# A change to a kernel

A Trainium2 kernel in raw Bass. Each change is traced through the code before it is run; then its result is given, and at the end why.

## The inputs

The reference program's inputs, by name, type and shape:

~~~text
x: float32 [2, 1024, 2048]
ctx_4096: float32 [2, 2048, 2048]
L0_xattn_x1_scale: float32 [1]
L0_xattn_x1_zp: float32 [1]
L0_xattn_x2_scale: float32 [1]
L0_xattn_x2_zp: float32 [1]
L0_ffn_codebooks: float32 [32, 128, 64]
L0_ffn_bias: float32 [2048]
L0_ffn_ln_weight: float32 [32]
L0_ffn_codes: int32 [32, 2048]
L0_ffn_centroids: int32 [32, 32]
~~~

## The kernel

This version passes the check below.

~~~python
from contextlib import ExitStack
import numpy as np
import concourse.bass as bass
from concourse import mybir
ALU = mybir.AluOpType
ACT = mybir.ActivationFunctionType
AX = mybir.AxisListType
F32 = mybir.dt.float32
F16 = mybir.dt.float16
U8 = mybir.dt.uint8
I32 = mybir.dt.int32
P = 128
NB = 512
EPS = 1e-5
X_SCALE = 256.0
W_TOP = 2.0 ** 14
TINY = 2.0 ** -100
def wait(engine, semaphore, value):
    if not (isinstance(value, int) and value <= 0):
        engine.wait_ge(semaphore, value)
class Tile:
    def __init__(self, t, half=None, odd=None):
        self.t = t
        self.half = t // 2 if half is None else half
        self.odd = t % 2 if odd is None else odd
def xattn_ffn(nc, x, ctx, s1, z1, s2, z2, codebooks, bias, lnw, codes, centroids, out):
    B, S, D = x.shape
    K, N = ctx.shape[1], ctx.shape[2]
    C, J, SUB = codebooks.shape
    O = codes.shape[1]
    NCL = centroids.shape[1]
    T = B * S // P
    TB = T // B
    KP = K // (2 * P)
    KT = D // P
    OB = O // NB
    G = KT // 4
    assert (T, TB, KP, KT, OB, N, D, K, J, SUB, C) == (16, 8, 8, 16, 4, 2048, 2048, 2048, P, 64, 32)
    x_v = x.rearrange("b s d -> (b s) d").rearrange("(t p) d -> t p d", p=P)
    out_v = out.rearrange("b s d -> (b s) d").rearrange("(t p) d -> t p d", p=P)
    ctx_v = [ctx[b].rearrange("(k p e) (h n) -> k h p e n", p=P, e=2, h=2) for b in range(B)]
    x1_dram = nc.dram_tensor("x1_spill", [T, P, D], F32).ap()
    xT_dram = nc.dram_tensor("x2T_spill", [T + 1, P, D], F32).ap()
    codes_dram = nc.dram_tensor("codes_u8", [OB, C, NB], U8).ap()
    cent_dram = nc.dram_tensor("centroids_u8", [C, NCL], U8).ap()
    with ExitStack() as es:
        def sb(name, shape, dt):
            return es.enter_context(nc.sbuf_tensor(name, shape, dt))
        def sem(name):
            return es.enter_context(nc.semaphore(name))
        r_big = sb("r_big", [P, 3 * KT * 2 * NB], F16)
        r_x = sb("r_x", [P, 2 * D], F32)
        r_x1 = sb("r_x1", [P, D], F32)
        r_x2 = sb("r_x2", [P, D], F32)
        r_xT = sb("r_xT", [P, 2 * D], F16)
        r_ctx = sb("r_ctx", [P, 2 * 2 * N // 2], F32)
        r_q1T = sb("r_q1T", [P, 2 * K], F16)
        w0 = sb("w0", [P, KT, 2, NB], F16)
        q1 = sb("q1", [P, K], U8)
        cbh = sb("cbh", [P, C, SUB], F16)
        cbl = sb("cbl", [P, C, SUB], F16)
        id16 = sb("id16", [P, P], F16)
        id32 = sb("id32", [P, P], F32)
        cw = sb("cw", [P, KT, 2 * NCL], F16)
        scores = sb("scores", [P, T, NCL], F32)
        score_lo = sb("score_lo", [P, NCL], F32)
        tmask = sb("tmask", [P, T], F32)
        cmask = sb("cmask", [P, NCL], F32)
        lnw_b = sb("lnw_b", [P, NCL], F32)
        stats1 = sb("stats1", [P, 4, 6], F32)
        stats2 = sb("stats2", [P, 4, 6], F32)
        sv = sb("sv", [P, 32], F32)
        q2 = r_big[:, 0:KP * 2 * N].rearrange("p (k e n) -> p k e n", k=KP, e=2)
        c8 = r_big[:, KP * 2 * N:].bitcast(U8).rearrange("p (k e n) -> p k e n", k=KP, e=2)
        codes0 = r_big[:, 6 * 2 * N:8 * 2 * N].bitcast(U8)[:, 0:C * NB]
        xt = [r_x[:, 0:D], r_x[:, D:2 * D]]
        x1 = r_x1[:, :]
        x2 = r_x2[:, :]
        xT = r_xT[:, :].rearrange("p (v k t) -> p v k t", v=2, k=KT)
        stage = [r_ctx[:, h * N:(h + 1) * N].rearrange("p (e n) -> p e n", e=2) for h in range(2)]
        q1T = [r_q1T[:, h * K:(h + 1) * K] for h in range(2)]
        cb32 = r_x1[:, :].rearrange("p (c s) -> p c s", c=C)
        codes32 = r_xT[0:C, :].bitcast(I32)
        cent32 = r_ctx[0:C, 0:NCL].bitcast(I32)
        codes8 = r_q1T[0:C, K:K + O // 2].bitcast(U8)
        cent8 = stats2[0:C, :, :].rearrange("p a b -> p (a b)").bitcast(U8)[:, 0:NCL]
        cent8_b = scores[:, :, :].rearrange("p a b -> p (a b)").bitcast(U8)[:, 0:C * NCL]
        cent_hot = r_q1T[:, K + O // 2:K + O // 2 + C * NCL]
        hot0 = [r_x2[:, h * NB:(h + 1) * NB].bitcast(F16) for h in range(2)]
        w123 = r_big[:, :].rearrange("p (w n) -> p w n", n=2 * NB)
        xo = [r_x[:, h * 3 * NB:(h + 1) * 3 * NB] for h in range(2)]
        y_u = r_x[:, 6 * NB:7 * NB]
        y_v = r_x[:, 7 * NB:8 * NB]
        bias_b = r_x1[:, :]
        xTin = [r_ctx[:, h * D:(h + 1) * D].bitcast(F16).rearrange("p (v k t) -> p v k t", v=2, k=KT)
                for h in range(2)]
        hot = [r_q1T[:, h * 2 * NB:(h + 1) * 2 * NB] for h in range(2)]
        code_g = [r_xT[:, h * D:(h + 1) * D].bitcast(U8) for h in range(2)]
        sm = [r_x2[:, h * T * NCL:(h + 1) * T * NCL].rearrange("p (t k) -> p t k", t=T) for h in range(3)]
        sm_col = [r_x2[:, 3 * T * NCL + h * T:3 * T * NCL + (h + 1) * T] for h in range(4)]
        def col(i, n=1):
            return sv[:, i:i + n]
        s1_c, s2_c, z1_c, z2_c = col(0), col(1), col(2), col(3)
        rs, ss, nz1, nz2 = col(4, 2), col(6), col(7), col(8)
        rs_pm, xs_pm = col(9, 2), col(11, 2)
        eps_c, mhalf, lane = col(13), col(14), col(15)
        wmax, wscale, winv = col(16), col(17), col(18)
        mv1, mv2 = col(19, 2), col(21, 2)
        v1, r1, ab1 = col(23), col(24), col(25, 3)
        v2, r2, ab2 = col(28), col(29), sb("ab2", [P, 3], F32)[:, :]
        t1, fence = col(30), col(31)
        credits = sb("credits", [P, 4], F32)
        wpow = sb("wpow", [P, 2], F32)
        half_c = sb("half_c", [P, T], F32)
        ps = es.enter_context(nc.psum_tensor("ps", [P, 8, NB], F32))
        q_ps = ps[:, 4, :].bitcast(F16).rearrange("p (k t) -> p k t", k=KP)
        x_ps = [ps[:, 5, :], ps[:, 6, :]]
        s_ps = ps[:, 7, :]
        cw_ps = ps[:, 0:2, :].rearrange("p a b -> p (a b)").rearrange("p (k n) -> p k n", k=KT)
        w_ps = [ps[:, 4:6, :], ps[:, 6:8, :]]
        consts_loaded = sem("consts_loaded")
        cb_loaded = sem("cb_loaded")
        codes_loaded = sem("codes_loaded")
        cent_loaded = sem("cent_loaded")
        codes8_ready = sem("codes8_ready")
        cent8_ready = sem("cent8_ready")
        codes_stored = sem("codes_stored")
        cent_stored = sem("cent_stored")
        codes0_loaded = sem("codes0_loaded")
        cent_b_loaded = sem("cent_b_loaded")
        pool_consts = sem("pool_consts")
        ids_cleared = sem("ids_cleared")
        id32_ready = sem("id32_ready")
        id16_ready = sem("id16_ready")
        scalars = sem("scalars_ready")
        w_abs = sem("w_absmax")
        w_all = sem("w_absmax_all")
        w_scaled = sem("w_scale_steps")
        cbh_ready = sem("cbh_ready")
        cbl_ready = sem("cbl_ready")
        cent_hot_ready = sem("cent_hot_ready")
        cw_done = sem("cw_done")
        cw_ready = sem("cw_ready")
        hot0_ready = sem("hot0_ready")
        w0_built = sem("w0_built")
        w0_dve = sem("w0_drained_dve")
        w0_act = sem("w0_drained_act")
        x_loaded = [sem("x_loaded_even"), sem("x_loaded_odd")]
        ctx_loaded = [sem("ctx_loaded_left"), sem("ctx_loaded_right")]
        c8_ready = sem("c8_ready")
        q2_act = sem("q2_by_act")
        q2_dve = sem("q2_by_dve")
        q2_used = sem("q2_used")
        st1_done = sem("stats1_done")
        mv1_ready = sem("mv1_ready")
        ln1_var, ln1_rstd, ln1_scale, ln1_prod, ln1_ready = [
            sem(f"ln1_{n}") for n in ("var", "rstd", "scale", "prod", "ready")]
        st2_done = sem("stats2_done")
        mv2_ready = sem("mv2_ready")
        ln2_var, ln2_rstd, ln2_scale, ln2_ready = [sem(f"ln2_{n}") for n in ("var", "rstd", "scale", "ready")]
        q1_ready = sem("q1_ready")
        q1_turned = sem("q1_turned")
        q1T_ready = sem("q1T_ready")
        main_done = sem("main_done")
        x1_written = sem("x1_written")
        x1_stored = sem("x1_stored")
        x2_ready = sem("x2_ready")
        x2_turned = sem("x2_turned")
        hi_ready = sem("hi_ready")
        lo_ready = sem("lo_ready")
        xT_stored = sem("xT_stored")
        score_done = sem("score_done")
        score_lo_out = sem("score_lo_out")
        score_kept = sem("score_kept")
        soft = sem("softmax_steps")
        soft_var = sem("softmax_var")
        soft_rstd = sem("softmax_rstd")
        soft_shifted = sem("softmax_shifted")
        soft_exp = sem("softmax_exp")
        masks_part = sem("masks_part")
        masks_ready = sem("masks_ready")
        bias_loaded = sem("bias_loaded")
        group_loaded = [sem("code_group_even"), sem("code_group_odd")]
        hot_ready = sem("hot_ready")
        w_built = sem("w_built")
        w_drained = sem("w_drained")
        xT_loaded = [sem("xT_loaded_even"), sem("xT_loaded_odd")]
        xo_loaded = [sem("xo_loaded_even"), sem("xo_loaded_odd")]
        y_done = sem("y_done")
        y_biased = sem("y_biased")
        y_early = sem("y_biased_first_tiles")
        y_masked = sem("y_masked")
        out_ready = sem("out_ready")
        out_stored = [sem("out_stored_even"), sem("out_stored_odd")]
        block = es.enter_context(nc.Block())
        CHUNKS = [[0, 1, 2], [3, 4, 5], [6, 7, 8], [9, 10, 11], [12, 13], [14, 15], [], []]
        def q2_by_dve(k, h):
            return h == 0 or k >= 6
        def walk(engine, tile, first, last):
            pairs = (last - first + 1) // 2
            with engine.Fori(0, pairs) as i:
                tile(Tile(i * 2 + first, i + first // 2, first % 2))
                tile(Tile(i * 2 + (first + 1), i + (first + 1) // 2, (first + 1) % 2))
        @block.sync
        def _(sp):
            def load_x(t, h):
                cols = slice(h * D // 2, (h + 1) * D // 2)
                sp.dma_start(xt[t.odd][:, cols], x_v[t.t][:, cols]).then_inc(x_loaded[t.odd], 16)
            def load_ctx(b, k, h):
                wait(sp, c8_ready, (b * KP + k - 1) * 2 + h + 1)
                sp.dma_start(stage[h], ctx_v[b][k, h]).then_inc(ctx_loaded[h], 16)
            load_x(Tile(0), 0)
            load_x(Tile(0), 1)
            for c, src in ((s1_c, s1), (s2_c, s2), (z1_c, z1), (z2_c, z2), (lnw_b[:, :], lnw)):
                sp.dma_start(c, src.partition_broadcast(P)).then_inc(consts_loaded, 16)
            sp.dma_start(codes32, codes).then_inc(codes_loaded, 16)
            sp.dma_start(cent32, centroids).then_inc(cent_loaded, 16)
            sp.dma_start(cb32, codebooks.rearrange("c j s -> j c s")).then_inc(cb_loaded, 16)
            sp.wait_ge(codes8_ready, 1)
            sp.dma_start(codes_dram.rearrange("b c n -> c b n"),
                         codes8.rearrange("c (b n) -> c b n", b=OB)).then_inc(codes_stored, 16)
            sp.wait_ge(cent8_ready, 1)
            sp.dma_start(cent_dram, cent8).then_inc(cent_stored, 16)
            load_ctx(0, 0, 0)
            load_ctx(0, 0, 1)
            sp.wait_ge(cent_stored, 16)
            sp.dma_start(cent8_b, cent_dram.rearrange("c k -> (c k)").partition_broadcast(P)).then_inc(cent_b_loaded, 16)
            sp.wait_ge(codes_stored, 16)
            sp.dma_start(codes0, codes_dram[0].rearrange("c n -> (c n)").partition_broadcast(P)).then_inc(codes0_loaded, 16)
            for k in range(1, KP):
                load_ctx(0, k, 0)
                load_ctx(0, k, 1)
                if k == 3:
                    load_x(Tile(1), 0)
                    load_x(Tile(1), 1)
            def tile(t, more_ctx=False, more_x=True):
                if more_ctx:
                    load_ctx(1, t.t, 0)
                    load_ctx(1, t.t, 1)
                for h in range(2):
                    sp.wait_ge(x1_written, t.t * 4 + (2 * h + 2))
                    if more_x:
                        load_x(Tile(t.t + 2, t.half + 1, t.odd), h)
                    cols = slice(h * D // 2, (h + 1) * D // 2)
                    sp.dma_start(x1_dram[t.t][:, cols], x1[:, cols]).then_inc(x1_stored, 16)
                    if h == 0 and not (isinstance(t.t, int) and t.t == 0):
                        store_xT(t, -1)
            def load_xT(t):
                sp.dma_start(r_ctx[:, t.odd * D:(t.odd + 1) * D], xT_dram[t.t + 1]).then_inc(xT_loaded[t.odd], 16)
            def store_xT(t, d):
                sp.wait_ge(lo_ready, (t.t + d) * 4 + 4)
                sp.dma_start(xT_dram[t.t + (d + 1)], r_xT[:, :].bitcast(F32)).then_inc(xT_stored, 16)
            tile(Tile(0), more_ctx=True)
            walk(sp, lambda t: tile(t, more_ctx=True), 1, 6)
            tile(Tile(7), more_ctx=True)
            tile(Tile(8))
            walk(sp, lambda t: tile(t), 9, 12)
            tile(Tile(13))
            sp.wait_ge(c8_ready, 2 * KP * B)
            sp.wait_ge(xT_stored, 16 * 13)
            load_xT(Tile(0))
            load_xT(Tile(1))
            tile(Tile(14), more_x=False)
            tile(Tile(15), more_x=False)
            store_xT(Tile(15), 0)
            sp.wait_ge(x1_stored, 32 * T)
            sp.wait_ge(x2_ready, T)
            sp.dma_start(bias_b, bias.partition_broadcast(P)).then_inc(bias_loaded, 16)
            sp.wait_ge(xT_stored, 16 * T)
            sp.wait_ge(score_done, T)
            def load_codes(g):
                odd = g.odd
                wait(sp, hot_ready, (g.t - 1) * 4)
                sp.dma_start(code_g[odd], codes_dram.rearrange("b (g c) n -> (b g) (c n)", c=8)[g.t + 4]
                             .partition_broadcast(P)).then_inc(group_loaded[odd], 16)
            def load_x1(t, stored, blocks):
                wait(sp, out_stored[t.odd], stored)
                sp.dma_start(xo[t.odd][:, 0:len(blocks) * NB],
                             x1_dram[t.t][:, blocks[0] * NB:(blocks[-1] + 1) * NB]).then_inc(xo_loaded[t.odd], 16)
            def step2(t, products, stored, blocks, group=None):
                if group is not None:
                    load_codes(group)
                sp.wait_ge(y_done, products)
                load_xT(t)
                load_x1(t, stored, blocks)
            def store(t, n_out, blocks):
                for n, ob in enumerate(blocks):
                    sp.wait_ge(out_ready, n_out + n + 1)
                    sp.dma_start(out_v[t.t][:, ob * NB:(ob + 1) * NB], xo[t.odd][:, n * NB:(n + 1) * NB]).then_inc(out_stored[t.odd], 16)
            load_codes(Tile(0))
            load_codes(Tile(1))
            load_x1(Tile(0), 0, [0])
            load_x1(Tile(1), 0, [0])
            sp.wait_ge(y_done, 1)
            load_xT(Tile(2))
            sp.wait_ge(y_done, 2)
            load_xT(Tile(3))
            for t in (2, 3):
                store(Tile(t - 2), t - 2, [0])
                load_x1(Tile(t), 16, [0])
            store(Tile(2), 2, [0])
            with sp.Fori(0, 5) as i:
                for j in range(2):
                    t = Tile(i * 2 + (4 + j), i + 2, j)
                    step2(t, t.t - 1, t.half * 16, [0], group=Tile(i * 2 + (2 + j), 0, j))
                    store(Tile(t.t - 1, 0, 1 - t.odd), t.t - 1, [0])
            for t in (14, 15):
                step2(Tile(t), t - 1, (t // 2) * 16, [0])
                store(Tile(t - 1), t - 1, [0])
            blocks = [1, 2, 3]
            step2(Tile(0), T - 1, 16 * 8, blocks)
            store(Tile(15), 15, [0])
            step2(Tile(1), T, 16 * 8, blocks)
            store(Tile(0), T, blocks)
            with sp.Fori(0, 7) as i:
                for j in range(2):
                    t = Tile(i * 2 + (2 + j), i + 1, j)
                    step2(t, t.t * 3 + (T - 3), t.half * 48 + 128, blocks)
                    store(Tile(t.t - 1, 0, 1 - t.odd), t.t * 3 + (T - 3), blocks)
            store(Tile(15), T + 45, blocks)
            for s in out_stored:
                sp.wait_ge(s, 16 * 8 * 4)
        @block.gpsimd
        def _(pool):
            nc.gpsimd.memset(id32[:, :], 0.0).then_inc(ids_cleared, 1)
            nc.gpsimd.memset(eps_c, EPS)
            nc.gpsimd.memset(mhalf, -0.5)
            nc.gpsimd.memset(half_c[:, :], -0.5)
            nc.gpsimd.memset(xs_pm[:, 0:1], X_SCALE)
            nc.gpsimd.memset(xs_pm[:, 1:2], -X_SCALE)
            nc.gpsimd.iota(lane, [[0, 1]], base=0, channel_multiplier=1,
                           allow_small_or_imprecise_dtypes=True).then_inc(pool_consts, 1)
            pool.wait_ge(ids_cleared, 1)
            nc.gpsimd.affine_select(out=id32[:, :], in_=id32[:, :], compare_op=ALU.not_equal, fill=1.0, base=0,
                                    pattern=[[-1, P]], channel_multiplier=1).then_inc(id32_ready, 1)
            pool.wait_ge(pool_consts, 1)
            def ln1(t):
                pool.wait_ge(mv1_ready, t.t + 1)
                nc.gpsimd.tensor_tensor(v1, mv1[:, 1:2], eps_c, ALU.add).then_inc(ln1_var, 1)
                pool.wait_ge(ln1_var, t.t + 1)
                nc.gpsimd.tensor_tensor(r1, v1, mhalf, ALU.pow).then_inc(ln1_rstd, 1)
                pool.wait_ge(ln1_rstd, t.t + 1)
                wait(pool, q1_ready, t.t)
                nc.gpsimd.tensor_tensor(ab1[:, 0:2], r1.to_broadcast([P, 2]), rs_pm, ALU.mult).then_inc(ln1_scale, 1)
                pool.wait_ge(ln1_scale, t.t + 1)
                nc.gpsimd.tensor_tensor(t1, mv1[:, 0:1], ab1[:, 1:2], ALU.mult).then_inc(ln1_prod, 1)
                pool.wait_ge(ln1_prod, t.t + 1)
                nc.gpsimd.tensor_tensor(ab1[:, 2:3], t1, z1_c, ALU.add).then_inc(ln1_ready, 1)
            def ln2(t):
                pool.wait_ge(mv2_ready, t.t + 1)
                nc.gpsimd.tensor_tensor(v2, mv2[:, 1:2], eps_c, ALU.add).then_inc(ln2_var, 1)
                pool.wait_ge(ln2_var, t.t + 1)
                nc.gpsimd.tensor_tensor(r2, v2, mhalf, ALU.pow).then_inc(ln2_rstd, 1)
                pool.wait_ge(ln2_rstd, t.t + 1)
                wait(pool, x2_ready, t.t)
                nc.gpsimd.tensor_tensor(ab2[:, 0:2], r2.to_broadcast([P, 2]), xs_pm, ALU.mult).then_inc(ln2_scale, 1)
                pool.wait_ge(ln2_scale, t.t + 1)
                nc.gpsimd.tensor_tensor(ab2[:, 2:3], mv2[:, 0:1], ab2[:, 1:2], ALU.mult).then_inc(ln2_ready, 1)
            pool.wait_ge(scalars, 4)
            ln1(Tile(0))
            pool.wait_ge(w_abs, 1)
            nc.gpsimd.partition_all_reduce(wmax, wpow[:, 0:1], P, bass.bass_isa.ReduceOp.max).then_inc(w_all, 1)
            def tile(t):
                ln1(Tile(t.t + 1))
                ln2(t)
            ln1(Tile(1))
            ln2(Tile(0))
            walk(pool, tile, 1, 6)
            tile(Tile(7))
            tile(Tile(8))
            walk(pool, tile, 9, 14)
            ln2(Tile(15))
            pool.wait_ge(soft_var, 1)
            nc.gpsimd.tensor_tensor(sm_col[2], sm_col[1], half_c[:, :], ALU.pow).then_inc(soft_rstd, 1)
            pool.wait_ge(masks_part, 1)
            nc.gpsimd.partition_all_reduce(cmask[:, :], lnw_b[:, :], P, bass.bass_isa.ReduceOp.max).then_inc(masks_ready, 1)
        @block.scalar
        def _(act):
            def quantise(t):
                act.wait_ge(x_loaded[t.odd], t.half * 32 + 32)
                act.wait_ge(ln1_ready, t.t + 1)
                wait(act, q1_turned, t.t)
                nc.scalar.activation(q1[:, :], xt[t.odd], ACT.Identity, bias=ab1[:, 2:3],
                                     scale=ab1[:, 0:1]).then_inc(q1_ready, 1)
            def drain_q1T(t):
                act.wait_ge(q1_turned, t.t + 1)
                wait(act, main_done, t.t * 4 - 4)
                nc.scalar.activation(q1T[t.odd], ps[:, 4, :].bitcast(U8), ACT.Identity, bias=nz1).then_inc(q1T_ready, 1)
            def normalise(t):
                act.wait_ge(ln2_ready, t.t + 1)
                nc.scalar.activation(x2, x1, ACT.Identity, bias=ab2[:, 2:3], scale=ab2[:, 0:1]).then_inc(x2_ready, 1)
            def drain_hi(t, g):
                act.wait_ge(x2_turned, t.t * 4 + (g + 1))
                if g == 0:
                    wait(act, xT_stored, t.t * 16)
                nc.scalar.activation(xT[:, 0, 4 * g:4 * g + 4, :], x_ps[g % 2].rearrange("p (k t) -> p k t", k=4),
                                     ACT.Copy).then_inc(hi_ready, 1)
            def widen(b, k, h):
                act.wait_ge(c8_ready, (b * KP + k) * 2 + h + 1)
                if b == 0 and k == 6 and h == 0:
                    act.wait_ge(hot0_ready, KT)
                if b == 1:
                    act.wait_ge(main_done, 4 * TB) if k == KP - 1 else act.wait_ge(q2_used, k + 1)
                cols = slice(h * N // 2, (h + 1) * N // 2)
                nc.scalar.activation(q2[:, k, :, cols], c8[:, k, :, cols], ACT.Identity, bias=nz2).then_inc(q2_act, 1)
            act.wait_ge(id32_ready, 1)
            nc.scalar.activation(id16[:, :], id32[:, :], ACT.Copy).then_inc(id16_ready, 1)
            act.wait_ge(scalars, 4)
            quantise(Tile(0))
            act.wait_ge(cbl_ready, 1)
            drain_q1T(Tile(0))
            act.wait_ge(cw_done, 1)
            nc.scalar.activation(cw[:, :, :], cw_ps, ACT.Copy).then_inc(cw_ready, 1)
            for k in range(KP):
                widen(0, k, 0)
                widen(0, k, 1)
                for w in CHUNKS[k]:
                    if w % 2:
                        act.wait_ge(w0_built, w + 1)
                        nc.scalar.activation(w0[:, w, :, :], w_ps[1], ACT.Copy).then_inc(w0_act, 1)
                if k == 5:
                    quantise(Tile(1))
                if k == 6:
                    act.wait_ge(codes_stored, 16)
                    act.wait_ge(cw_done, 1)
                    drain_q1T(Tile(1))
            def tile(t, last=False):
                before = Tile(t.t - 1, None if isinstance(t.t, int) else 0, 1 - t.odd)
                normalise(before)
                drain_hi(before, 0)
                drain_hi(before, 1)
                if not last:
                    quantise(Tile(t.t + 1, t.half + t.odd, 1 - t.odd))
                drain_hi(before, 2)
                drain_hi(before, 3)
                if not last:
                    drain_q1T(Tile(t.t + 1, t.half + t.odd, 1 - t.odd))
            tile(Tile(1))
            walk(act, tile, 2, 5)
            tile(Tile(6))
            mine = [(k, h) for k in range(KP) for h in range(2) if not q2_by_dve(k, h)]
            normalise(Tile(6))
            widen(1, *mine[0])
            drain_hi(Tile(6), 0)
            drain_hi(Tile(6), 1)
            widen(1, *mine[1])
            quantise(Tile(8))
            widen(1, *mine[2])
            drain_hi(Tile(6), 2)
            drain_hi(Tile(6), 3)
            widen(1, *mine[3])
            drain_q1T(Tile(8))
            widen(1, *mine[4])
            widen(1, *mine[5])
            tile(Tile(8))
            walk(act, tile, 9, 14)
            tile(Tile(15), last=True)
            normalise(Tile(15))
            for g in range(G):
                drain_hi(Tile(15), g)
            act.wait_ge(soft_shifted, 1)
            nc.scalar.activation(sm[0], sm[1], ACT.Exp).then_inc(soft_exp, 1)
        @block.tensor
        def _(pe):
            def turn_q1(t):
                pe.wait_ge(q1_ready, t.t + 1)
                wait(pe, q1T_ready, t.t)
                pairs = q1[:, :].bitcast(F16)
                for k in range(KP):
                    mm = pe.transpose(q_ps[:, k, :], pairs[:, k * P:(k + 1) * P], id16[:, :])
                mm.then_inc(q1_turned, 1)
            def turn_x2(t, g):
                if g == 0:
                    pe.wait_ge(x2_ready, t.t + 1)
                if g >= 2:
                    pe.wait_ge(lo_ready, t.t * 4 + (g - 1))
                for k in range(4):
                    mm = pe.transpose(x_ps[g % 2][:, k * P:(k + 1) * P],
                                      x2[:, (4 * g + k) * P:(4 * g + k + 1) * P], id32[:, :])
                mm.then_inc(x2_turned, 1)
            def score(t):
                pe.wait_ge(lo_ready, t.t * 4 + 4)
                for k in range(KT):
                    pe.matmul(s_ps[:, 0:2 * NCL], xT[:, 0, k, :], cw[:, k, :], start=(k == 0), stop=False)
                for k in range(KT):
                    mm = pe.matmul(s_ps[:, 0:NCL], xT[:, 1, k, :], cw[:, k, 0:NCL], start=False, stop=(k == KT - 1))
                mm.then_inc(score_done, 1)
            def product(t, k, e, n):
                lhs = q1T[t.odd].rearrange("p (k t e) -> p k t e", k=KP, e=2)
                return pe.matmul(ps[:, n, :], lhs[:, k, :, e], q2[:, k, e, n * NB:(n + 1) * NB],
                                 start=(k == 0 and e == 0), stop=(k == KP - 1 and e == 1))
            def tile(t, last=False):
                before = Tile(t.t - 1, 0, 1 - t.odd)
                pe.wait_ge(q1T_ready, t.t + 1)
                for n in range(4):
                    wait(pe, x1_written, t.t * 4 + (n - 3))
                    for k in range(KP):
                        if (n, k) == (1, 5):
                            turn_x2(before, 0)
                            turn_x2(before, 1)
                        if (n, k) == (2, 4):
                            turn_x2(before, 2)
                            turn_x2(before, 3)
                        if (n, k) == (3, 2) and not last:
                            turn_q1(Tile(t.t + 1, 0, 1 - t.odd))
                        if (n, k) == (3, 6):
                            score(before)
                        for e in range(2):
                            mm = product(t, k, e, n)
                    mm.then_inc(main_done, 1)
            def tile_by_pairs(t, between, ready):
                pe.wait_ge(q1T_ready, t.t + 1)
                for k in range(KP):
                    between(k)
                    for h in range(2):
                        ready(k, h)
                        for e in range(2):
                            for n in (2 * h, 2 * h + 1):
                                if k == 0 and e == 0:
                                    wait(pe, x1_written, t.t * 4 + (n - 3))
                                mm = product(t, k, e, n)
                                if k == KP - 1 and e == 1:
                                    mm.then_inc(main_done, 1)
                    if t.t == TB - 1 and k < KP - 1:
                        mm.then_inc(q2_used, 1)
            def build(w, c, banks, one_hot, signal):
                for v, cb in ((0, cbh), (1, cbl)):
                    for e in range(2):
                        mm = pe.matmul(banks[e * SUB:(e + 1) * SUB, v, :], cb[:, 2 * c + e, :],
                                       one_hot[:, e * NB:(e + 1) * NB], start=True, stop=True)
                mm.then_inc(signal, 1)
            pe.wait_ge(id16_ready, 1)
            turn_q1(Tile(0))
            pe.wait_ge(cbh_ready, 1)
            pe.wait_ge(cbl_ready, 1)
            pe.wait_ge(cent_hot_ready, 1)
            for k in range(KT):
                for v, cb in ((0, cbh), (1, cbl)):
                    for e in range(2):
                        mm = pe.matmul(cw_ps[e * SUB:(e + 1) * SUB, k, v * NCL:(v + 1) * NCL], cb[:, 2 * k + e, :],
                                       cent_hot[:, (2 * k + e) * NCL:(2 * k + e + 1) * NCL], start=True, stop=True,
                                       skip_group_check=True)
            mm.then_inc(cw_done, 1)
            def between_0(k):
                for w in CHUNKS[k]:
                    pe.wait_ge(hot0_ready, w + 1)
                    if w == 0:
                        pe.wait_ge(q1T_ready, 1)
                    if w >= 2:
                        pe.wait_ge(w0_act if w % 2 else w0_dve, w // 2)
                    build(w, w, w_ps[w % 2], hot0[w % 2], w0_built)
                if k == 0:
                    pe.wait_ge(cw_ready, 1)
                if k == KP - 1:
                    pe.wait_ge(w0_dve, KT // 2)
                    pe.wait_ge(w0_act, KT // 2)
                    turn_q1(Tile(1))
            tile_by_pairs(Tile(0), between_0, lambda k, h: pe.wait_ge(q2_act, 2 * k + h + 1))
            walk(pe, tile, 1, 6)
            def between_7(k):
                if k == 4:
                    turn_x2(Tile(6), 0)
                    turn_x2(Tile(6), 1)
                if k == 6:
                    turn_x2(Tile(6), 2)
                    turn_x2(Tile(6), 3)
                if k == 7:
                    turn_q1(Tile(8))
            tile_by_pairs(Tile(7), between_7, lambda k, h: None)
            score(Tile(6))
            def between_8(k):
                if k == 4:
                    turn_x2(Tile(7), 0)
                    turn_x2(Tile(7), 1)
                if k == 6:
                    turn_x2(Tile(7), 2)
                    turn_x2(Tile(7), 3)
                if k == 7:
                    turn_q1(Tile(9))
            def ready_8(k, h):
                all_ = [(a, b) for a in range(k + 1) for b in range(2) if (a, b) <= (k, h)]
                if q2_by_dve(k, h):
                    pe.wait_ge(q2_dve, sum(q2_by_dve(*a) for a in all_))
                else:
                    pe.wait_ge(q2_act, 2 * KP + sum(not q2_by_dve(*a) for a in all_))
            tile_by_pairs(Tile(8), between_8, ready_8)
            score(Tile(7))
            walk(pe, tile, 9, 14)
            tile(Tile(15), last=True)
            def y_block(xin, w, bank, before_k=None):
                for k in range(KT):
                    if before_k is not None:
                        before_k(k)
                    pe.matmul(ps[:, bank, :], xin[:, 0, k, :], w(k, 0), start=(k == 0), stop=False)
                    pe.matmul(ps[:, bank, :], xin[:, 0, k, :], w(k, 1), start=False, stop=False)
                    mm = pe.matmul(ps[:, bank, :], xin[:, 1, k, :], w(k, 0), start=False, stop=(k == KT - 1))
                mm.then_inc(y_done, 1)
            def w0_part(k, v):
                return w0[:, k, v, :]
            def last_of_phase1(k):
                if k == 8:
                    turn_x2(Tile(15), 0)
                    turn_x2(Tile(15), 1)
                if k == 11:
                    turn_x2(Tile(15), 2)
                    turn_x2(Tile(15), 3)
                if k == 14:
                    score(Tile(15))
            pe.wait_ge(xT_loaded[0], 16)
            pe.wait_ge(x1_written, 4 * T - 1)
            y_block(xTin[0], w0_part, 2, last_of_phase1)
            pe.wait_ge(xT_loaded[1], 16)
            pe.wait_ge(x1_written, 4 * T)
            y_block(xTin[1], w0_part, 3)
            pe.wait_ge(score_kept, T)
            with pe.Fori(0, 3) as i:
                for j in range(4):
                    t = Tile(i * 4 + (2 + j), i * 2 + (2 + j) // 2, j % 2)
                    pe.wait_ge(xT_loaded[t.odd], t.half * 16 + 16)
                    pe.wait_ge(y_biased, t.t - 1)
                    def between(k, i=i, j=j):
                        if k < 6 or k % 3:
                            return
                        c = k // 3 - 2
                        pe.wait_ge(hot_ready, i * 16 + (4 * j + c + 1))
                        pe.wait_ge(w_drained, i * 16 + (4 * j + c + 1))
                        build(None, 4 * j + c, w_ps[c % 2], hot[c % 2], w_built)
                    y_block(xTin[t.odd], w0_part, t.odd, between)
            for t in (Tile(14), Tile(15)):
                pe.wait_ge(xT_loaded[t.odd], 16 * 8)
                pe.wait_ge(y_biased, t.t - 1)
                y_block(xTin[t.odd], w0_part, t.odd)
            pe.wait_ge(w_drained, 2 + 3 * KT)
            with pe.Fori(0, T // 2) as i:
                for j in range(2):
                    pe.wait_ge(xT_loaded[j], i * 16 + 16 * 9)
                    for n in range(3):
                        m = 3 * j + n
                        pe.wait_ge(y_biased, i * 6 + (T + m - 1))
                        y_block(xTin[j], lambda k, v, n=n: w123[:, n * KT + k, v * NB:(v + 1) * NB], m % 2)
        @block.vector
        def _(dve):
            def bn1(t):
                dve.wait_ge(x_loaded[t.odd], t.half * 32 + 32)
                for n in range(4):
                    bn = nc.vector.bn_stats(stats1[:, n, :], xt[t.odd][:, n * NB:(n + 1) * NB])
                bn.then_inc(st1_done, 1)
                dve.wait_ge(st1_done, t.t + 1)
                nc.vector.memset(fence, 0.0)
                nc.vector.bn_aggr(mv1, stats1[:, :, :]).then_inc(mv1_ready, 1)
            def quantise_ctx(b, k, h):
                dve.wait_ge(ctx_loaded[h], (b * KP + k) * 16 + 16)
                if b == 1:
                    dve.wait_ge(q2_act, k * 2 + (h + 1))
                slot = c8[:, k, :, :] if isinstance(k, int) else c8[:, bass.ds(k, 1), :, :].rearrange("p a e n -> p (a e) n")
                nc.vector.tensor_scalar(slot[:, :, h * N // 2:(h + 1) * N // 2], stage[h], rs[:, 1:2], z2_c,
                                        ALU.mult, ALU.add).then_inc(c8_ready, 1)
            def residual(t, n):
                cols = slice(n * NB, (n + 1) * NB)
                dve.wait_ge(main_done, t.t * 4 + (n + 1))
                if n == 0:
                    wait(dve, x1_stored, t.t * 32)
                    wait(dve, x2_ready, t.t)
                nc.vector.scalar_tensor_tensor(x1[:, cols], ps[:, n, :], ss, xt[t.odd][:, cols],
                                               ALU.mult, ALU.add).then_inc(x1_written, 1)
                dve.wait_ge(x1_written, t.t * 4 + (n + 1))
                bn = nc.vector.bn_stats(stats2[:, n, :], x1[:, cols])
                if n == 3:
                    bn.then_inc(st2_done, 1)
                    dve.wait_ge(st2_done, t.t + 1)
                    nc.vector.memset(fence, 0.0)
                    nc.vector.bn_aggr(mv2, stats2[:, :, :]).then_inc(mv2_ready, 1)
            def drain_lo(t, g):
                dve.wait_ge(hi_ready, t.t * 4 + (g + 1))
                nc.vector.tensor_tensor(xT[:, 1, 4 * g:4 * g + 4, :], x_ps[g % 2].rearrange("p (k t) -> p k t", k=4),
                                        xT[:, 0, 4 * g:4 * g + 4, :], ALU.subtract).then_inc(lo_ready, 1)
            def keep_score(t):
                dve.wait_ge(score_done, t.t + 1)
                nc.vector.tensor_copy(score_lo[:, :], s_ps[:, NCL:2 * NCL]).then_inc(score_lo_out, 1)
                dve.wait_ge(score_lo_out, t.t + 1)
                where = scores[:, t.t, :] if isinstance(t.t, int) else scores[:, bass.ds(t.t, 1), :].rearrange("p a k -> p (a k)")
                nc.vector.tensor_tensor(where, s_ps[:, 0:NCL], score_lo[:, :], ALU.add).then_inc(score_kept, 1)
            dve.wait_ge(consts_loaded, 16 * 5)
            nc.vector.reciprocal(rs, sv[:, 0:2]).then_inc(scalars, 1)
            nc.vector.tensor_tensor(ss, s1_c, s2_c, ALU.mult)
            nc.vector.tensor_scalar(sv[:, 7:9], sv[:, 2:4], -1.0, None, ALU.mult).then_inc(scalars, 1)
            dve.wait_ge(scalars, 2)
            nc.vector.tensor_copy(rs_pm[:, 0:1], rs[:, 0:1]).then_inc(scalars, 1)
            nc.vector.tensor_scalar(rs_pm[:, 1:2], rs[:, 0:1], -1.0, None, ALU.mult).then_inc(scalars, 1)
            dve.wait_ge(codes_loaded, 16)
            nc.vector.tensor_copy(codes8, codes32).then_inc(codes8_ready, 1)
            dve.wait_ge(cent_loaded, 16)
            nc.vector.tensor_copy(cent8, cent32).then_inc(cent8_ready, 1)
            bn1(Tile(0))
            dve.wait_ge(cb_loaded, 16)
            nc.vector.tensor_reduce(wpow[:, 0:1], cb32, AX.XY, ALU.max, apply_absolute_value=True).then_inc(w_abs, 1)
            dve.wait_ge(w_all, 1)
            nc.vector.tensor_scalar(wpow[:, 1:2], wmax, TINY, None, ALU.max).then_inc(w_scaled, 1)
            dve.wait_ge(w_scaled, 1)
            nc.vector.tensor_scalar(wpow[:, 0:1].bitcast(I32), wpow[:, 1:2].bitcast(I32), 0x7F800000, None,
                                    ALU.bitwise_and).then_inc(w_scaled, 1)
            dve.wait_ge(w_scaled, 2)
            nc.vector.tensor_scalar(winv, wpow[:, 0:1], 1.0 / (W_TOP * X_SCALE), None, ALU.mult)
            nc.vector.reciprocal(wpow[:, 1:2], wpow[:, 0:1]).then_inc(w_scaled, 1)
            dve.wait_ge(w_scaled, 3)
            nc.vector.tensor_scalar(wscale, wpow[:, 1:2], W_TOP, None, ALU.mult).then_inc(w_scaled, 1)
            dve.wait_ge(w_scaled, 4)
            nc.vector.tensor_scalar(cbh[:, :, :], cb32, wscale, None, ALU.mult).then_inc(cbh_ready, 1)
            dve.wait_ge(cbh_ready, 1)
            nc.vector.scalar_tensor_tensor(cbl[:, :, :].rearrange("p c s -> p (c s)"), r_x1[:, :], wscale,
                                           cbh[:, :, :].rearrange("p c s -> p (c s)"),
                                           ALU.mult, ALU.subtract).then_inc(cbl_ready, 1)
            dve.wait_ge(cent_b_loaded, 16)
            dve.wait_ge(pool_consts, 1)
            nc.vector.tensor_scalar(cent_hot, cent8_b, lane, None, ALU.is_equal).then_inc(cent_hot_ready, 1)
            for k in range(KP):
                quantise_ctx(0, k, 0)
                quantise_ctx(0, k, 1)
                for w in CHUNKS[k]:
                    dve.wait_ge(codes0_loaded, 16)
                    wait(dve, w0_built, w - 1)
                    nc.vector.tensor_scalar(hot0[w % 2], codes0[:, 2 * w * NB:(2 * w + 2) * NB], lane, None,
                                            ALU.is_equal).then_inc(hot0_ready, 1)
                    if w >= 1 and w % 2:
                        drain_w0 = w - 1
                        dve.wait_ge(w0_built, drain_w0 + 1)
                        nc.vector.tensor_copy(w0[:, drain_w0, :, :], w_ps[0]).then_inc(w0_dve, 1)
                if k == 5:
                    bn1(Tile(1))
            for n in range(4):
                residual(Tile(0), n)
            quantise_ctx(1, 0, 0)
            quantise_ctx(1, 0, 1)
            def tile(t, more_ctx=False, last=False):
                before = Tile(t.t - 1, 0, 1 - t.odd)
                residual(t, 0)
                if not last:
                    bn1(Tile(t.t + 1, t.half + t.odd, 1 - t.odd))
                drain_lo(before, 0)
                drain_lo(before, 1)
                if more_ctx:
                    quantise_ctx(1, t.t, 0)
                residual(t, 1)
                drain_lo(before, 2)
                drain_lo(before, 3)
                if more_ctx:
                    quantise_ctx(1, t.t, 1)
                residual(t, 2)
                keep_score(before)
                residual(t, 3)
            def widen(k, h):
                dve.wait_ge(c8_ready, (KP + k) * 2 + h + 1)
                dve.wait_ge(main_done, 4 * TB) if k == KP - 1 else dve.wait_ge(q2_used, k + 1)
                cols = slice(h * N // 2, (h + 1) * N // 2)
                nc.vector.tensor_scalar(q2[:, k, :, cols], c8[:, k, :, cols], nz2, None, ALU.add).then_inc(q2_dve, 1)
            walk(dve, lambda t: tile(t, more_ctx=True), 1, 6)
            bn1(Tile(8))
            widen(0, 0)
            widen(1, 0)
            quantise_ctx(1, 7, 0)
            widen(2, 0)
            drain_lo(Tile(6), 0)
            drain_lo(Tile(6), 1)
            quantise_ctx(1, 7, 1)
            widen(3, 0)
            widen(4, 0)
            drain_lo(Tile(6), 2)
            drain_lo(Tile(6), 3)
            widen(5, 0)
            for n in range(4):
                residual(Tile(7), n)
            for k in (6, 7):
                widen(k, 0)
                widen(k, 1)
            keep_score(Tile(6))
            bn1(Tile(9))
            for g in range(G):
                drain_lo(Tile(7), g)
            for n in range(4):
                residual(Tile(8), n)
            keep_score(Tile(7))
            walk(dve, lambda t: tile(t), 9, 14)
            tile(Tile(15), last=True)
            for g in range(G):
                drain_lo(Tile(15), g)
            keep_score(Tile(15))
            for i, credited in enumerate((w_drained, w_drained, y_biased, y_biased)):
                nc.vector.memset(credits[:, i:i + 1], 0.0).then_inc(credited, 1)
            step = [0]
            def link(ins):
                step[0] += 1
                ins.then_inc(soft, 1)
                dve.wait_ge(soft, step[0])
            def over(c):
                return c.unsqueeze(2).to_broadcast([P, T, NCL])
            dve.wait_ge(score_kept, T)
            link(nc.vector.tensor_scalar(sm[0], scores[:, :, :], winv, None, ALU.mult))
            link(nc.vector.tensor_reduce(sm_col[0], sm[0], AX.X, ALU.add))
            link(nc.vector.tensor_scalar(sm_col[0], sm_col[0], 1.0 / NCL, None, ALU.mult))
            link(nc.vector.tensor_tensor(sm[1], sm[0], over(sm_col[0]), ALU.subtract))
            link(nc.vector.tensor_tensor(sm[2], sm[1], sm[1], ALU.mult))
            link(nc.vector.tensor_reduce(sm_col[0], sm[2], AX.X, ALU.add))
            nc.vector.tensor_scalar(sm_col[1], sm_col[0], 1.0 / NCL, EPS, ALU.mult, ALU.add).then_inc(soft_var, 1)
            dve.wait_ge(soft_rstd, 1)
            link(nc.vector.tensor_tensor(sm[2], sm[1], over(sm_col[2]), ALU.mult))
            link(nc.vector.tensor_tensor(sm[0], sm[2], lnw_b[:, :].unsqueeze(1).to_broadcast([P, T, NCL]), ALU.mult))
            link(nc.vector.tensor_reduce(sm_col[0], sm[0], AX.X, ALU.max))
            nc.vector.tensor_tensor(sm[1], sm[0], over(sm_col[0]), ALU.subtract).then_inc(soft_shifted, 1)
            dve.wait_ge(soft_exp, 1)
            link(nc.vector.tensor_reduce(sm_col[0], sm[0], AX.X, ALU.add))
            link(nc.vector.tensor_scalar(sm_col[0], sm_col[0], 0.5, None, ALU.mult))
            link(nc.vector.tensor_tensor(sm[1], sm[0], over(sm_col[0]), ALU.is_gt))
            nc.vector.tensor_reduce(tmask[:, :], sm[1], AX.X, ALU.max)
            nc.vector.tensor_reduce(lnw_b[:, :], sm[1].rearrange("p t k -> p k t"), AX.X, ALU.max).then_inc(masks_part, 1)
            dve.wait_ge(bias_loaded, 16)
            dve.wait_ge(masks_ready, 1)
            def finish(t, n_done, ob, n, bank, early=False):
                cols = slice(n * NB, (n + 1) * NB)
                token = tmask[:, t.t:t.t + 1] if isinstance(t.t, int) else tmask[:, bass.ds(t.t, 1)]
                kc = NCL // OB
                dve.wait_ge(y_done, n_done + 1)
                nc.vector.scalar_tensor_tensor(y_u, ps[:, bank, :], winv, bias_b[:, ob * NB:(ob + 1) * NB],
                                               ALU.mult, ALU.add).then_inc(y_early if early else y_biased, 1)
                dve.wait_ge(y_early if early else y_biased, n_done + 1)
                nc.vector.scalar_tensor_tensor(
                    y_v.rearrange("p (k o) -> p k o", k=kc), y_u.rearrange("p (k o) -> p k o", k=kc), token,
                    cmask[:, ob * kc:(ob + 1) * kc].unsqueeze(2).to_broadcast([P, kc, NB // kc]),
                    ALU.mult, ALU.mult).then_inc(y_masked, 1)
                dve.wait_ge(y_masked, n_done + 1)
                return xo[t.odd][:, cols]
            def write(t, n_done, loaded, where):
                dve.wait_ge(xo_loaded[t.odd], loaded)
                nc.vector.tensor_tensor(where, y_v, where, ALU.add).then_inc(out_ready, 1)
            for t in (Tile(0), Tile(1)):
                write(t, t.t, 16, finish(t, t.t, 0, 0, 2 + t.odd, early=True))
            with dve.Fori(0, 3) as i:
                for j in range(4):
                    odd = j % 2
                    dve.wait_ge(group_loaded[odd], i * 32 + (j // 2 * 16 + 16))
                    for c in range(6):
                        if c < 4:
                            if not c < 2:
                                dve.wait_ge(w_built, i * 16 + (4 * j + c - 1))
                            nc.vector.tensor_scalar(hot[c % 2], code_g[odd][:, 2 * c * NB:(2 * c + 2) * NB], lane,
                                                    None, ALU.is_equal).then_inc(hot_ready, 1)
                        if c >= 2:
                            w = 4 * j + c - 2
                            dve.wait_ge(w_built, i * 16 + (w + 1))
                            nc.vector.tensor_scalar(
                                w123[:, bass.ds(i * 16 + w, 1), :].rearrange("p a n -> p (a n)"),
                                w_ps[(c - 2) % 2].rearrange("p a n -> p (a n)"), 1.0, None,
                                ALU.mult).then_inc(w_drained, 1)
                    t = Tile(i * 4 + (2 + j), i * 2 + (2 + j) // 2, odd)
                    where = finish(t, t.t, 0, 0, odd)
                    write(t, t.t, t.half * 16 + 16, where)
            for t in (Tile(14), Tile(15)):
                write(t, t.t, 16 * 8, finish(t, t.t, 0, 0, t.odd))
            with dve.Fori(0, T // 2) as i:
                for j in range(2):
                    t = Tile(i * 2 + j, i, j)
                    for n in range(3):
                        m = 3 * j + n
                        where = finish(t, i * 6 + (T + m), n + 1, n, m % 2)
                        write(t, i * 6 + (T + m), i * 16 + 16 * 9, where)
_INS = ["x", "ctx_4096", "L0_xattn_x1_scale", "L0_xattn_x1_zp", "L0_xattn_x2_scale", "L0_xattn_x2_zp",
        "L0_ffn_codebooks", "L0_ffn_bias", "L0_ffn_ln_weight", "L0_ffn_codes", "L0_ffn_centroids"]
def kernel(**inputs):
    import concourse.bacc as _bacc
    from concourse.bass_utils import run_bass_kernel_spmd as _run
    nc = _bacc.Bacc("TRN2", target_bir_lowering=False, num_devices=1)
    arrays, args = {}, []
    for name in _INS:
        a = np.ascontiguousarray(inputs[name])
        arrays[f"in_{name}"] = a
        args.append(nc.dram_tensor(f"in_{name}", a.shape, mybir.dt.from_np(a.dtype), kind="ExternalInput").ap())
    shape = np.shape(inputs["x"])
    args.append(nc.dram_tensor("out_0", shape, F32, kind="ExternalOutput").ap())
    xattn_ffn(nc, *args)
    r = _run(nc, [arrays], core_ids=[0])
    return r.results[0]["out_0"]
~~~

## The check

Each version is built for the chip and then run in the instruction-level simulator with its race detector on. The run must end, and the outputs must be finite and agree with the reference within bounds. A version can fail by a data race, a semaphore race, a deadlock, NaN or inf, wrong values, a read of memory that it has not written, or a refusal by the build. The simulator fills memory that was never written with NaN and refuses most reads of bytes that still belong to an earlier tile.

## Change 1, to the kernel above

~~~diff
--- before.py
+++ after.py
@@ -77,7 +77,8 @@
         x1 = r_x1[:, :]
         x2 = r_x2[:, :]
         xT = r_xT[:, :].rearrange("p (v k t) -> p v k t", v=2, k=KT)
-        stage = [r_ctx[:, h * N:(h + 1) * N].rearrange("p (e n) -> p e n", e=2) for h in range(2)]
+        stage = [region.rearrange("p (e n) -> p e n", e=2)
+                 for region in (r_ctx[:, 0:N], r_ctx[:, N:2 * N], r_xT[:, :].bitcast(F32), r_x1[:, :])]
         q1T = [r_q1T[:, h * K:(h + 1) * K] for h in range(2)]
         cb32 = r_x1[:, :].rearrange("p (c s) -> p c s", c=C)
         codes32 = r_xT[0:C, :].bitcast(I32)
@@ -146,7 +147,7 @@
         w0_dve = sem("w0_drained_dve")
         w0_act = sem("w0_drained_act")
         x_loaded = [sem("x_loaded_even"), sem("x_loaded_odd")]
-        ctx_loaded = [sem("ctx_loaded_left"), sem("ctx_loaded_right")]
+        ctx_loaded = [sem(f"ctx_stage{i}_loaded") for i in range(4)]
         c8_ready = sem("c8_ready")
         q2_act = sem("q2_by_act")
         q2_dve = sem("q2_by_dve")
@@ -194,6 +195,10 @@
         out_stored = [sem("out_stored_even"), sem("out_stored_odd")]
         block = es.enter_context(nc.Block())
         CHUNKS = [[0, 1, 2], [3, 4, 5], [6, 7, 8], [9, 10, 11], [12, 13], [14, 15], [], []]
+        def stage_of(b, k, h):
+            if b == 0:
+                return k % 2 * 2 + h, k // 2 + 1
+            return h, k + (KP // 2 + 1)
         def q2_by_dve(k, h):
             return h == 0 or k >= 6
         def walk(engine, tile, first, last):
@@ -207,8 +212,13 @@
                 cols = slice(h * D // 2, (h + 1) * D // 2)
                 sp.dma_start(xt[t.odd][:, cols], x_v[t.t][:, cols]).then_inc(x_loaded[t.odd], 16)
             def load_ctx(b, k, h):
-                wait(sp, c8_ready, (b * KP + k - 1) * 2 + h + 1)
-                sp.dma_start(stage[h], ctx_v[b][k, h]).then_inc(ctx_loaded[h], 16)
+                if b == 0:
+                    wait(sp, c8_ready, (k - 2) * 2 + h + 1 if k >= 2 else 0)
+                else:
+                    first = isinstance(k, int) and k == 0
+                    sp.wait_ge(c8_ready, (KP - 2) * 2 + h + 1 if first else (KP + k - 1) * 2 + h + 1)
+                i = stage_of(b, k, h)[0]
+                sp.dma_start(stage[i], ctx_v[b][k, h]).then_inc(ctx_loaded[i], 16)
             load_x(Tile(0), 0)
             load_x(Tile(0), 1)
             for c, src in ((s1_c, s1), (s2_c, s2), (z1_c, z1), (z2_c, z2), (lnw_b[:, :], lnw)):
@@ -229,6 +239,8 @@
             sp.dma_start(codes0, codes_dram[0].rearrange("c n -> (c n)").partition_broadcast(P)).then_inc(codes0_loaded, 16)
             for k in range(1, KP):
                 load_ctx(0, k, 0)
+                if k == 1:
+                    sp.wait_ge(cbl_ready, 1)
                 load_ctx(0, k, 1)
                 if k == 3:
                     load_x(Tile(1), 0)
@@ -498,7 +510,7 @@
                         if (n, k) == (1, 5):
                             turn_x2(before, 0)
                             turn_x2(before, 1)
-                        if (n, k) == (2, 4):
+                        if (n, k) == (2, 6):
                             turn_x2(before, 2)
                             turn_x2(before, 3)
                         if (n, k) == (3, 2) and not last:
@@ -649,11 +661,12 @@
                 nc.vector.memset(fence, 0.0)
                 nc.vector.bn_aggr(mv1, stats1[:, :, :]).then_inc(mv1_ready, 1)
             def quantise_ctx(b, k, h):
-                dve.wait_ge(ctx_loaded[h], (b * KP + k) * 16 + 16)
+                i, n = stage_of(b, k, h)
+                dve.wait_ge(ctx_loaded[i], n * 16)
                 if b == 1:
                     dve.wait_ge(q2_act, k * 2 + (h + 1))
                 slot = c8[:, k, :, :] if isinstance(k, int) else c8[:, bass.ds(k, 1), :, :].rearrange("p a e n -> p (a e) n")
-                nc.vector.tensor_scalar(slot[:, :, h * N // 2:(h + 1) * N // 2], stage[h], rs[:, 1:2], z2_c,
+                nc.vector.tensor_scalar(slot[:, :, h * N // 2:(h + 1) * N // 2], stage[i], rs[:, 1:2], z2_c,
                                         ALU.mult, ALU.add).then_inc(c8_ready, 1)
             def residual(t, n):
                 cols = slice(n * NB, (n + 1) * NB)
@@ -727,6 +740,7 @@
                         nc.vector.tensor_copy(w0[:, drain_w0, :, :], w_ps[0]).then_inc(w0_dve, 1)
                 if k == 5:
                     bn1(Tile(1))
+            dve.wait_ge(c8_ready, 2 * KP)
             for n in range(4):
                 residual(Tile(0), n)
             quantise_ctx(1, 0, 0)
~~~

### Trace

1. The hunks in order.
 - `stage` grows from two to four views: r_ctx left, r_ctx right, all of r_xT as F32, all of r_x1.
 - `ctx_loaded` becomes four semaphores.
 - `stage_of` maps (b,k,h) to a stage index and a load count.
 - `load_ctx` has new c8_ready waits and uses `stage[i]`.
 - SP waits `cbl_ready >= 1` before load_ctx(0,1,1).
 - In PE `tile`, turn_x2 groups 2 and 3 move from (2,4) to (2,6).
 - `quantise_ctx` uses the new index and count.
 - DVE waits `c8_ready >= 2*KP` before residual(Tile(0)).

2. Shapes. r_xT is [P, 2*D] F16, 4096 halves, so 2048 F32. r_x1 is 2048 F32. N = 2048, and `"p (e n) -> p e n"` with e=2 gives [P,2,1024], matching `ctx_v[b][k,h]` = p e n with n = 1024. There is no new SBUF. Semaphores rise by two; the kernel had roughly 95.

3. Counts from `stage_of`. For b=0, k=0: stages 0,1, n=1; k=1: stages 2,3, n=1; k=2: stages 0,1, n=2; k=6: stages 0,1, n=4; k=7: stages 2,3, n=4. So stages 0,1 receive four loads in b=0. For b=1: stage h, n = k+5; k=0 gives 5, k=7 gives 12. Each matches the running load count. With k a loop expression, `k + 5` times 16 is an affine expression as before. `k % 2` and `k // 2` run only with b==0, where k is an int.

4. Can two loads in flight share a ctx_loaded count? Load (0,2,0) to stage 0 waits c8_ready (2-2)*2+0+1 = 1. That increment follows quantise (0,0,0), which waited ctx_loaded[0] >= 16, so the first load has landed in full. For (0,3,1): wait (1)*2+2 = 4, the quantise of (0,1,1). For (0,7,0): 5*2+1 = 11, the quantise of (0,5,0). c8_ready is incremented by DVE in order k0h0, k0h1, k1h0 and so on, so the count for (k,h) is 2k+h+1, which agrees.

5. b=1. k=0: wait (KP-2)*2+h+1 = 13 or 14, the quantise of (0,6,h), last user of stage h. k=1: (8+1-1)*2+h+1 = 17+h, the quantise of (1,0,h). k=7: 29+h. Tile(0) of SP calls load_ctx(1,0) with an int k; walk passes expressions from 1, for which `isinstance` is false. Tile(7) passes an int 7, first is False. The index closes.

6. What lives in r_xT before stage 2? `codes32 = r_xT[0:C, :].bitcast(I32)`: DMA, then DVE copies to codes8. Load (0,1,0) on SP follows `sp.wait_ge(codes8_ready, 1)`, and that copy's increment is on codes8_ready. So read before overwrite is ordered.

7. What lives in r_x1 before stage 3? `cb32`, read by the tensor_reduce (w_abs), the cbh tensor_scalar and the cbl scalar_tensor_tensor. SP waits cbl_ready >= 1 before load_ctx(0,1,1). DVE passes w_all, which follows w_abs, and cbh_ready, before cbl, so all three reads are before it. Hot0 and the other aliases use r_x2, not these.

8. Does the cbl_ready wait on SP cause a cycle? cbl needs cb_loaded, w_all (Pool: mv1_ready, scalars, ln1(0), w_abs). ln1(0) needs x loaded and `wait(pool, q1_ready, 0)`, which is skipped. SP issued all those loads earlier: x, consts, codes, cent, cb. cent8_ready and codes8_ready precede. Load_ctx(0,1,0) before it needs no wait. Then DVE proceeds to cent_b_loaded, already issued. No cycle here. ACT's drain_q1T(0) also waits cbl_ready, with no effect on SP.

9. Order of ctx loads against the DVE: DVE quantise (0,0,*) needs stages 0,1, issued before cent_b. Load (0,2,0) at c8>=1, then on. SP at k==3 loads x tile 1, into xt[1], as before. Fine: r_x is untouched.

10. codes0 sits in r_big, at 6*2*N halves onward to 8*2*N, i.e. q2's k = 6,7. Untouched.

11. Last uses of r_xT as stage 2: quantise (0,7,0), c8_ready 15. First later writer: ACT drain_hi(Tile(0),0) writing xT[:,0,0:4,:], during ACT tile(1). It waits x2_turned >= 1, from PE turn_x2(0,0), which waits x2_ready >= 1, from normalise(0), which waits ln2_ready 1, mv2_ready 1, which needs residual(Tile(0)) on DVE. Is the quantise ordered? DVE now waits c8_ready >= 16 before residual(0,0), hence complete before those increments. That closes r_xT's write-after-read, and also the DVE write by drain_lo.

12. r_x1 as stage 3: last quantise (0,7,1), c8_ready 16; residual(0,0) writes x1, after the new wait. A same-engine write after read is closed by the same line. Does c8_ready exceed 16 before? quantise (1,0) comes afterwards on DVE, so the wait is met precisely by the sixteenth.

13. Can anything still be written to r_xT or r_x1 by a ctx DMA later? Stages 2,3 have no loads in b=1. The last, (0,7,1), is awaited by DVE at ctx_loaded[3] >= 64. Good.

14. x1_spill reads: SP stores x1 after x1_written. xT stores read r_xT after lo_ready. No conflict with step 13's loads.

15. Does the SP stream now block? Load_ctx(1,0,0) waits 13, from DVE's k=6 quantise. That quantise needs loads issued earlier. SP has issued all (0,k) first; (0,7,1) waits c8 12. Then SP's `x1_written` wait follows. No cycle. DVE at k=5 calls bn1(Tile(1)), whose x load SP issued at k==3; SP reaches it after load (0,3,1) waiting c8 >= 4, which DVE reaches with (0,1,1), loaded earlier. DVE's chunks in k=0..1 depend on w0_built, thus PE, cw_ready, ACT widen waits on c8_ready, none on SP beyond codes0, issued before k=1.

16. Stage 0 in b=1 against earlier quantises: load (1,0,0) now may be in flight while DVE quantises (0,7,*) from stages 2,3. Disjoint memory. Its semaphore: ctx_loaded[0] reaches 80 only with load five, and no DVE wait on 64 is outstanding, since quantise (0,6,0) was passed at c8 13. The wait values are distinct.

17. Later r_ctx use: load_xT into r_ctx waits c8_ready 32, unaffected. cent32 in r_ctx[0:C] is read before cent8_ready, which SP awaits before load_ctx(0,0,0).

18. The PE move. In tile, turn_x2(before,2) now at (2,6), needing lo_ready t*4+1 of before, which DVE gives after residual(t,0), bn1. Group 3 needs lo_ready +2. DVE: drain_lo 0,1 then residual(t,1) then drain_lo 2,3, then residual(t,2), which needs main_done of n=2. PE completes n=2 after turn groups 2,3, no dependence on residual 2. drain_lo 2 needs hi_ready 3, which ACT gives after quantise(t+1), needing x loaded, bn1 and q1_turned of t, all earlier. Could residual(t,1) need anything from group 2? It needs main_done n=1 only, passed before.

19. Is the transpose bank safe at (2,6)? x_ps banks 5,6; products use banks 0..3; q_ps bank 4; s_ps bank 7. turn_q1 at (3,2) and score at (3,6) remain after it, so order among turns is kept. Score waits lo_ready 4 of before, supplied by drain_lo 3 after ACT drain_hi 3. Then ACT drain_q1T follows drain_hi 3. No loop is formed: turn_q1 at (3,2) waits q1_ready only, and q1T_ready t, passed.

20. DMA queues: completion order between SP loads is not assumed, since each stage has its own semaphore; the Trainium skill (DMA page) says a shared one across in-flight DMAs may pass early. `load_ctx(0,0,*)` precedes cent_b_loaded unchanged.

21. A remaining question: the race detector and the write of stage 2 by DMA after codes32's DMA write: SP awaited codes8_ready, which followed codes_loaded. The r_x1 case likewise through cb_loaded. Also ACT widen reading c8 waits c8_ready, unaltered counts.

22. Weighing: the riskiest new accesses are the ctx DMA into r_x1, closed by `sp.wait_ge(cbl_ready, 1)`, and the reuse of r_xT and r_x1 by tile 0, closed by `dve.wait_ge(c8_ready, 2 * KP)`. No open fault was found, so the forecast is a pass.

Verdict before the run: it passes the check (chance of passing: 88 in 100).

### Result

The version passed the check.

## Why change 1 passed

A near version failed with a data race:

~~~text
RaceCondition: Single-core race (core 0)
WRITE(r_x1) without proper synchronization with prior op READ(r_x1) which is DVE instruction #68, but this WRITE is only synchronized with DVE instructions through #67.
[cut]
~~~

From that version to this one:

~~~diff
--- before.py
+++ after.py
@@ -741,4 +741,5 @@
                 if k == 5:
                     bn1(Tile(1))
+            dve.wait_ge(c8_ready, 2 * KP)
             for n in range(4):
                 residual(Tile(0), n)
~~~

The riskiest place is `r_x1`, which is now `stage[3]`. It is last read by `quantise_ctx(0, 7, 1)` and next written by `residual(Tile(0), 0)`, both on the vector engine.

That residual waits for `main_done` 1. For tile 0, block n=0 finishes in the k=7, h=0 pass, which waits for `q2_act` 2*7+0+1 = 15. `widen(0, 7, 0)` waits for `c8_ready` 14+0+1 = 15, so the chain covers `quantise_ctx(0, 7, 0)` and not the sixteenth.

The message fits this exactly: READ(r_x1) is DVE #68, and the write is synchronised only through #67. It does not name the writer; the residual is likely. `dve.wait_ge(c8_ready, 2 * KP)` raises the covered count to 16, and the near version differs only by lacking that line.

The rule, that the checker wants a wait or an explicit drain even between two conflicting accesses of the vector engine, is inferred from the message and the one-line diff, since the message does not name the writer. Before change 1, `r_x1` was last read by the `cbl` step, and both ctx stages lay in `r_ctx`, so the same residual was covered.

The ctx DMA into `r_x1` is kept behind the codebook reads by `sp.wait_ge(cbl_ready, 1)`. What a chip would do without the added line is not run.

The trace in hindsight. Step 12 decided it: it names the last `r_x1` read, `quantise (0,7,1), c8_ready 16`, and the line before `residual(0,0)`. It did not work out that `main_done` 1 alone carries only `c8_ready` 15, which is why the line is needed.

Step 2 is false in "roughly 95": the kernel before the change declares 86 semaphores, and the change makes 88. Step 7 is false in "the other aliases use r_x2": `bias_b` is also `r_x1` and `code_g` lies in `r_xT`, but both are loaded long after the staging ends, so the verdict does not change.

The pass settles, for the checker, the moved `turn_x2` groups of steps 18 and 19 and the load counts of steps 3 to 5. No step rested on left-out lines.

To carry over. When a staging buffer is given a region that the same engine later writes, count how far the writer's existing waits reach back: a wait through another engine's partial result may cover every staged read but the last.
